# Cross-attention output projection moved to split half-precision matmuls, with per-batch load semaphores for x

A Trainium2 kernel in raw Bass, reviewed for correctness before it was run.

## The reference

~~~python
import numpy as np
import jax
import jax.numpy as jnp
def _softmax(x, axis=-1):
    return jax.nn.softmax(x, axis=axis)
def _gelu(x):
    return jax.nn.gelu(x, approximate=True)
def _silu(x):
    return jax.nn.silu(x)
def _sigmoid(x):
    return jax.nn.sigmoid(x)
def _layernorm(x, axis=-1, eps=1e-05):
    m = jnp.mean(x, axis=axis, keepdims=True)
    v = jnp.var(x, axis=axis, keepdims=True)
    return (x - m) / jnp.sqrt(v + eps)
def _scatter_add(tgt, idx, src, axis=0):
    return tgt.at[idx].add(src)
def _segment_sum(src, seg, n):
    return jax.ops.segment_sum(src, seg, n)
kernel_name = 'mk_decoder_preln_d1_seqx_r8_6e1b73'
def setup_inputs(seed: int=0):
    np.random.seed(seed)
    _w = jnp.asarray
    def _rec_inputs():
        import jax
        import jax.numpy as jnp
        _rk = jax.random.key(seed)
        x = -0.0003929 + 0.9999 * jax.random.normal(jax.random.fold_in(_rk, 1), (8, 128, 512), jnp.float32)
        _lenS = 128 - jax.random.randint(jax.random.fold_in(_rk, 7), (8,), 0, max(1, 128 // 4) + 1, jnp.int32)
        _lenS2 = 128 - jax.random.randint(jax.random.fold_in(_rk, 8), (8,), 0, max(1, 128 // 4) + 1, jnp.int32)
        _ctx_4096P = jax.random.normal(jax.random.fold_in(_rk, 11), (8, 16, 512), jnp.float32)
        _ctx_4096c = jax.random.dirichlet(jax.random.fold_in(_rk, 511), 0.3 * jnp.ones((16,), jnp.float32), (8, 128))
        _ctx_4096t = jnp.einsum('bsk,bkd->bsd', _ctx_4096c, _ctx_4096P)
        _ctx_4096t = _ctx_4096t * jax.lax.rsqrt(jnp.mean(jnp.square(_ctx_4096t)) + 1e-12) * 0.953939
        ctx_4096 = 2.81802e-05 + 1.00001 * (_ctx_4096t + 0.3 * jax.random.normal(jax.random.fold_in(_rk, 611), (8, 128, 512), jnp.float32))
        itok_BxS2_0_2047 = jax.random.randint(jax.random.fold_in(_rk, 12), (8, 128), 0, 256, jnp.int32)
        return (x, ctx_4096, itok_BxS2_0_2047)
    x, ctx_4096, itok_BxS2_0_2047 = _rec_inputs()
    def _L0_attn_setup():
        import jax, jax.numpy as jnp
        import numpy as np
        D_MODEL, N_HEADS, LATENT, ROPE = (512, 128, 64, 64)
        HEAD_DIM = D_MODEL // N_HEADS
        B, S = (2, 128)
        key = jax.random.key(seed)
        ks = jax.random.split(key, 9)
        def w(k, i, o):
            return jax.random.normal(k, (i, o), dtype=jnp.float32) * (1.0 / np.sqrt(i))
        return {'x': jax.random.normal(ks[0], (B, S, D_MODEL), dtype=jnp.float32), 'Wq_down': w(ks[1], D_MODEL, LATENT), 'Wq_up': w(ks[2], LATENT, N_HEADS * HEAD_DIM), 'Wq_rope': w(ks[3], D_MODEL, N_HEADS * ROPE), 'Wkv_down': w(ks[4], D_MODEL, LATENT), 'Wk_up': w(ks[5], LATENT, N_HEADS * HEAD_DIM), 'Wv_up': w(ks[6], LATENT, N_HEADS * HEAD_DIM), 'Wk_rope': w(ks[7], D_MODEL, ROPE), 'Wo': w(ks[8], N_HEADS * HEAD_DIM, D_MODEL)}
    _L0_attn_all = _L0_attn_setup()
    _L0_attn_in = {k: v for k, v in _L0_attn_all.items() if k in ('Wq_down', 'Wq_up', 'Wq_rope', 'Wkv_down', 'Wk_up', 'Wv_up', 'Wk_rope', 'Wo')}
    del _L0_attn_all
    def _L0_xattn_setup():
        import jax, jax.numpy as jnp
        import numpy as np
        HIDDEN = 512
        N_HEADS = 32
        N_KV_HEADS = 8
        HEAD_DIM = HIDDEN // N_HEADS
        N_REP = N_HEADS // N_KV_HEADS
        ROPE_THETA = 10000.0
        B, S = (2, 256)
        def _rotate_half(x):
            x1, x2 = jnp.split(x, 2, axis=-1)
            return jnp.concatenate((-x2, x1), axis=-1)
        def _rope_cos_sin(position_ids):
            inv_freq = 1.0 / ROPE_THETA ** (jnp.arange(0, HEAD_DIM, 2, dtype=jnp.float32) / HEAD_DIM)
            freqs = position_ids[..., None].astype(jnp.float32) * inv_freq
            emb = jnp.concatenate((freqs, freqs), axis=-1)
            return (jnp.cos(emb)[:, None, :, :], jnp.sin(emb)[:, None, :, :])
        key = jax.random.key(seed)
        ks = jax.random.split(key, 9)
        sc = 1.0 / np.sqrt(HIDDEN)
        query = jax.random.normal(ks[0], (B, S, HIDDEN), jnp.float32)
        key_t = jax.random.normal(ks[1], (B, S, HIDDEN), jnp.float32)
        value = jax.random.normal(ks[2], (B, S, HIDDEN), jnp.float32)
        position_ids = jnp.sort(jax.random.randint(ks[3], (B, S), 0, S), axis=-1)
        Wq = jax.random.normal(ks[4], (HIDDEN, N_HEADS * HEAD_DIM), jnp.float32) * sc
        Wk = jax.random.normal(ks[5], (HIDDEN, N_KV_HEADS * HEAD_DIM), jnp.float32) * sc
        Wv = jax.random.normal(ks[6], (HIDDEN, N_KV_HEADS * HEAD_DIM), jnp.float32) * sc
        Wo = jax.random.normal(ks[7], (N_HEADS * HEAD_DIM, HIDDEN), jnp.float32) * sc
        return {'query': query, 'key': key_t, 'value': value, 'position_ids': position_ids, 'Wq': Wq, 'Wk': Wk, 'Wv': Wv, 'Wo': Wo}
    _L0_xattn_all = _L0_xattn_setup()
    _L0_xattn_in = {k: v for k, v in _L0_xattn_all.items() if k in ('Wq', 'Wk', 'Wv', 'Wo')}
    del _L0_xattn_all
    def _L0_ffn_setup():
        import jax, jax.numpy as jnp
        import numpy as np
        B, S, D_IN, D_OUT = (2, 256, 512, 512)
        E, K, R = (8, 2, 16)
        SCALING = 32.0 / 16.0
        key = jax.random.key(seed)
        ks = jax.random.split(key, 6)
        x = jax.random.normal(ks[0], (B, S, D_IN), dtype=jnp.float32)
        gate_w = jax.random.normal(ks[1], (E, D_IN), dtype=jnp.float32) * 0.02
        base_w = jax.random.normal(ks[2], (D_OUT, D_IN), dtype=jnp.float32) * 0.02
        base_b = jax.random.normal(ks[3], (D_OUT,), dtype=jnp.float32) * 0.02
        lora_A = jax.random.normal(ks[4], (E, R, D_IN), dtype=jnp.float32) * 0.02
        lora_B = jax.random.normal(ks[5], (E, D_OUT, R), dtype=jnp.float32) * 0.02
        return {'x': x, 'gate_w': gate_w, 'base_w': base_w, 'base_b': base_b, 'lora_A': lora_A, 'lora_B': lora_B}
    _L0_ffn_all = _L0_ffn_setup()
    _L0_ffn_in = {k: v for k, v in _L0_ffn_all.items() if k in ('gate_w', 'base_w', 'base_b', 'lora_A', 'lora_B')}
    del _L0_ffn_all
    return {'x': x, 'ctx_4096': ctx_4096, 'itok_BxS2_0_2047': itok_BxS2_0_2047, 'L0_attn_Wq_down': _L0_attn_in['Wq_down'], 'L0_attn_Wq_up': _L0_attn_in['Wq_up'], 'L0_attn_Wq_rope': _L0_attn_in['Wq_rope'], 'L0_attn_Wkv_down': _L0_attn_in['Wkv_down'], 'L0_attn_Wk_up': _L0_attn_in['Wk_up'], 'L0_attn_Wv_up': _L0_attn_in['Wv_up'], 'L0_attn_Wk_rope': _L0_attn_in['Wk_rope'], 'L0_attn_Wo': _L0_attn_in['Wo'], 'L0_xattn_Wq': _L0_xattn_in['Wq'], 'L0_xattn_Wk': _L0_xattn_in['Wk'], 'L0_xattn_Wv': _L0_xattn_in['Wv'], 'L0_xattn_Wo': _L0_xattn_in['Wo'], 'L0_ffn_gate_w': _L0_ffn_in['gate_w'], 'L0_ffn_base_w': _L0_ffn_in['base_w'], 'L0_ffn_base_b': _L0_ffn_in['base_b'], 'L0_ffn_lora_A': _L0_ffn_in['lora_A'], 'L0_ffn_lora_B': _L0_ffn_in['lora_B']}
def reference(x, ctx_4096, itok_BxS2_0_2047, L0_attn_Wq_down, L0_attn_Wq_up, L0_attn_Wq_rope, L0_attn_Wkv_down, L0_attn_Wk_up, L0_attn_Wv_up, L0_attn_Wk_rope, L0_attn_Wo, L0_xattn_Wq, L0_xattn_Wk, L0_xattn_Wv, L0_xattn_Wo, L0_ffn_gate_w, L0_ffn_base_w, L0_ffn_base_b, L0_ffn_lora_A, L0_ffn_lora_B):
    import jax
    import jax.numpy as jnp
    def _L0_attn_ref(x, Wq_down, Wq_up, Wq_rope, Wkv_down, Wk_up, Wv_up, Wk_rope, Wo):
        import jax, jax.numpy as jnp
        import numpy as np
        D_MODEL, N_HEADS, LATENT, ROPE = (512, 128, 64, 64)
        HEAD_DIM = D_MODEL // N_HEADS
        B, S = (2, 128)
        b, s, _ = x.shape
        c_q = x @ Wq_down
        c_kv = x @ Wkv_down
        q_c = (c_q @ Wq_up).reshape(b, s, N_HEADS, HEAD_DIM)
        q_r = (x @ Wq_rope).reshape(b, s, N_HEADS, ROPE)
        k_c = (c_kv @ Wk_up).reshape(b, s, N_HEADS, HEAD_DIM)
        v_c = (c_kv @ Wv_up).reshape(b, s, N_HEADS, HEAD_DIM)
        k_r = x @ Wk_rope
        scale = jnp.asarray((HEAD_DIM + ROPE) ** 0.5, x.dtype)
        scores = (jnp.einsum('bqhd,bkhd->bhqk', q_c, k_c) + jnp.einsum('bqhd,bkd->bhqk', q_r, k_r)) / scale
        attn = jax.nn.softmax(scores, axis=-1)
        out = jnp.einsum('bhqk,bkhd->bqhd', attn, v_c)
        out = out.reshape(b, s, N_HEADS * HEAD_DIM)
        return out @ Wo
    def _L0_xattn_ref(query, key, value, position_ids, Wq, Wk, Wv, Wo):
        import jax, jax.numpy as jnp
        import numpy as np
        HIDDEN = 512
        N_HEADS = 32
        N_KV_HEADS = 8
        HEAD_DIM = HIDDEN // N_HEADS
        N_REP = N_HEADS // N_KV_HEADS
        ROPE_THETA = 10000.0
        B, S = (2, 256)
        def _rotate_half(x):
            x1, x2 = jnp.split(x, 2, axis=-1)
            return jnp.concatenate((-x2, x1), axis=-1)
        def _rope_cos_sin(position_ids):
            inv_freq = 1.0 / ROPE_THETA ** (jnp.arange(0, HEAD_DIM, 2, dtype=jnp.float32) / HEAD_DIM)
            freqs = position_ids[..., None].astype(jnp.float32) * inv_freq
            emb = jnp.concatenate((freqs, freqs), axis=-1)
            return (jnp.cos(emb)[:, None, :, :], jnp.sin(emb)[:, None, :, :])
        nb, q_len, _ = query.shape
        q = jnp.einsum('bse,ef->bsf', query, Wq).reshape(nb, q_len, N_HEADS, HEAD_DIM).transpose(0, 2, 1, 3)
        k = jnp.einsum('bse,ef->bsf', key, Wk).reshape(nb, q_len, N_KV_HEADS, HEAD_DIM).transpose(0, 2, 1, 3)
        v = jnp.einsum('bse,ef->bsf', value, Wv).reshape(nb, q_len, N_KV_HEADS, HEAD_DIM).transpose(0, 2, 1, 3)
        cos, sin = _rope_cos_sin(position_ids)
        q = q * cos + _rotate_half(q) * sin
        k = k * cos + _rotate_half(k) * sin
        k = jnp.repeat(k, N_REP, axis=1)
        v = jnp.repeat(v, N_REP, axis=1)
        scale = 1.0 / jnp.sqrt(jnp.asarray(HEAD_DIM, q.dtype))
        scores = jnp.einsum('bhqd,bhkd->bhqk', q, k) * scale
        probs = jax.nn.softmax(scores, axis=-1)
        ctx = jnp.einsum('bhqk,bhkd->bhqd', probs, v)
        ctx = ctx.transpose(0, 2, 1, 3).reshape(nb, q_len, N_HEADS * HEAD_DIM)
        return jnp.einsum('bsf,fe->bse', ctx, Wo)
    def _L0_ffn_ref(x, gate_w, base_w, base_b, lora_A, lora_B):
        import jax, jax.numpy as jnp
        import numpy as np
        B, S, D_IN, D_OUT = (2, 256, 512, 512)
        E, K, R = (8, 2, 16)
        SCALING = 32.0 / 16.0
        gate_logits = jnp.einsum('bsd,ed->bse', x, gate_w)
        weights, selected = jax.lax.top_k(gate_logits, K)
        weights = jax.nn.softmax(weights.astype(jnp.float32), axis=2).astype(x.dtype)
        result = jnp.einsum('bsd,od->bso', x, base_w) + base_b
        w_full = jnp.sum(jax.nn.one_hot(selected, E, dtype=x.dtype) * weights[..., None], axis=2)
        low = jnp.einsum('bsd,erd->ebsr', x, lora_A)
        lora_out = jnp.einsum('ebsr,eor,bse->bso', low, lora_B, w_full)
        result = result + SCALING * lora_out
        return result
    x = x + _L0_attn_ref(_layernorm(x, axis=-1), L0_attn_Wq_down, L0_attn_Wq_up, L0_attn_Wq_rope, L0_attn_Wkv_down, L0_attn_Wk_up, L0_attn_Wv_up, L0_attn_Wk_rope, L0_attn_Wo)
    x = x + _L0_xattn_ref(_layernorm(x, axis=-1), ctx_4096, ctx_4096, itok_BxS2_0_2047, L0_xattn_Wq, L0_xattn_Wk, L0_xattn_Wv, L0_xattn_Wo)
    x = x + _L0_ffn_ref(_layernorm(x, axis=-1), L0_ffn_gate_w, L0_ffn_base_w, L0_ffn_base_b, L0_ffn_lora_A, L0_ffn_lora_B)
    return x
_drawn_inputs = setup_inputs
def setup_inputs(seed=0):
    import zlib
    import numpy as np
    out = dict(_drawn_inputs(seed))
    spreads = {}
    factors = {'L0_ffn_base_b': 3.738}
    for name, (base, spread) in spreads.items():
        noise = np.random.default_rng([zlib.crc32(name.encode()), seed]).standard_normal(out[name].shape)
        drawn = base * np.exp(spread * noise) if base else spread * noise
        out[name] = jnp.asarray(drawn.astype(out[name].dtype))
    for name, factor in factors.items():
        out[name] = (out[name] * factor).astype(out[name].dtype)
    return out
~~~

## The kernel before

This version passed the check below.

Parts that the change does not touch are left out, as marked.

~~~python
import math
from contextlib import ExitStack
import concourse.bass as bass
from concourse import mybir
F32 = mybir.dt.float32
F16 = mybir.dt.float16
I32 = mybir.dt.int32
ALU = mybir.AluOpType
ACT = mybir.ActivationFunctionType
AX = mybir.AxisListType
P = 128
B, S, DM = 8, 128, 512
TOK = B * S
KT = DM // P
HALF = TOK // 2
EPS = 1e-5
WS = 256.0
H, HD, RD, LAT = 128, 4, 64, 64
GH = 4
NG = H // GH
HT = H // KT
GW = GH * RD
CR = 3 * HD
CROW = RD
MROW = RD + GH * CR
MS = 16.0
ATT_SCALE = float(HD + RD) ** -0.5
VC = HD + 1
XH, NKV, XD_, THETA = 32, 8, 16, 10000.0
REP = XH // NKV
HF = XD_ // 2
XT_H = P // XD_
XS = float(XD_) ** -0.5
XVC = XD_ + 1
KW = NKV * XD_
XROW = P // 2
X3 = 3 * XD_
UQ, UC = XT_H // 2, XT_H // 2 + XT_H // REP
NU = B * KT
TWO_PI = (6.28125, 0.0019340515136718750, 1.2556659146e-06)
MAGIC = 1.5 * 2 ** 23
E, R, SCALING = 8, 16, 2.0
AG = E * R + E
def build(nc, x, ctxT, pos, wdkr, wup, wqr, wo, xwq, xwkv, xwo, bw, ag, lb, bb, out):
    es = ExitStack()
    with es:
        def sem(name):
            return es.enter_context(nc.semaphore(name))
# ... lines 49 to 89 left out
        QC = sb("QC", [P, 2, 2, GH, HALF], F16)
        t2_at = top[0]
        QS = sb("QS", [P, 2, 2, GH, HALF], F16)
        KC = sb("KC", [P, 2, TOK], F16)
        KS = sb("KS", [P, TOK], F16)
        pr_at = top[0]
        PR = sb("PR", [P, B, GH * S])
        v_at = top[0]
        V = sb("V", [P, B, H, VC])
        Vg = sb("Vg", [P, 2, B, 32])
        os_at = top[0]
        OS = sb("OS", [P, 2, GH * S])
# ... lines 102 to 118 left out
        CS = sb("CS", [P, 2, TOK], F16)
        assert top[0] <= os_at + 2 * GH * S * 4
        top[0] = end1 - 4 * KT * TOK * 2
        U = sb("U", [P, KT, TOK])
        SU = sb("SU", [P, KT, TOK])
# ... lines 124 to 126 left out
        kvw_h = sb("kvw_h", [P, KT, 2 * KW], F16)
        kvw_l = sb("kvw_l", [P, KT, 2 * KW], F16)
        assert top[0] <= v_at + B * H * VC * 4
        top[0] = end1 - 4 * KT * TOK * 2
        ctx_raw = sb("ctx_raw", [P, KT, TOK])
        CTh = sb("CTh", [P, KT, TOK], F16)
        CTl = sb("CTl", [P, KT, TOK], F16)
        top[0] = phase
        lb_sb = sb("lb_sb", [P, DM])
        bias = sb("bias", [P, DM])
        Wxh = sb("Wxh", [P, KT, DM], F16)
        Wxl = sb("Wxl", [P, KT, DM], F16)
        bwh = sb("bwh", [P, KT, DM], F16)
        bwl = sb("bwl", [P, KT, DM], F16)
        agh = sb("agh", [P, KT, AG], F16)
        agl = sb("agl", [P, KT, AG], F16)
        id16 = sb("id16", [P, P], F16)
        kst = sb("kst", [P, 2, NKV, 2, XROW], F16)
        qst = sb("qst", [P, 2, XH, XROW], F16)
        pn = sb("pn", [P, 3, 2, DM])
        Ah = sb("Ah", [P, 3, 2, KT, S], F16)
        Al = sb("Al", [P, 3, 2, KT, S], F16)
        rt = sb("rt", [P, 2, DM])
        qr = sb("qr", [P, DM])
        KQ = sb("KQ", [P, 2, UC, S], F16)
        xvz = sb("xvz", [P, B, NKV, 32])
        xm = sb("xm", [P, 4, REP])
        XP = sb("XP", [P, 4, REP, S])
        XPT = sb("XPT", [P, 4, REP, S])
        OW = sb("OW", [P, 2 * S])
        rz = sb("rz", [P, XT_H])
        O2 = sb("O2", [P, 2, DM])
        O2T = sb("O2T", [P, 2, KT, S])
        ex = sb("ex", [P, E])
        mx = sb("mx", [P, 1])
        gt = sb("gt", [P, E, E])
        eq = sb("eq", [P, E, E])
        rank = sb("rank", [P, E])
        low = sb("low", [P, 2, AG])
        lowT = sb("lowT", [P, 2, S])
        assert top[0] <= end1 - 4 * KT * TOK * 2
        PS = es.enter_context(nc.psum_tensor("PS", [P, 8, 512], F32))
        PT16 = PS[:, 0, :].bitcast(F16)
        YD = nc.dram_tensor("q_content_parts", [H, CR, TOK], F16, kind="Internal").ap()
        XD = nc.dram_tensor("k_content_parts", [H, CR, TOK], F16, kind="Internal").ap()
        OD = nc.dram_tensor("head_outputs", [NG, GH * VC, GH, B, S], F32, kind="Internal").ap()
        s_x, s_wd, s_up, s_wo = sem("x_in"), sem("wd_in"), sem("up_in"), sem("wo_in")
        s_zero, s_fill, s_id = sem("zeroed"), sem("filled"), sem("ident_ready")
        s_con = sem("constants")
        s_dch, s_pch = sem("dve_chain"), sem("pool_chain")
        s_wdh, s_wds = sem("wd_high"), sem("wd_split")
        s_c, s_ce, s_cl, s_kc = sem("c_ready"), sem("c_high"), sem("c_low"), sem("k_copied")
        s_u, s_uh, s_ul, s_uv = sem("up_ready"), sem("up_high"), sem("up_low"), sem("v_out")
        s_yx = [sem("content_stored0"), sem("content_stored1")]
        s_w = [sem("w_in0"), sem("w_in1")]
        s_ws = sem("w_split")
        s_vg = sem("vg_ready")
        s_q, s_qh, s_ql = sem("q_ready"), sem("q_high"), sem("q_low")
        s_y = [sem("y_in0"), sem("y_in1")]
# ... lines 186 to 196 left out
        s_kv, s_kvo, s_kvr, s_kx = sem("kv_ready"), sem("kv_out"), sem("k_roped"), sem("k_spread")
        s_xh, s_xl = sem("weights_high"), sem("weights_low")
        n_var = [sem(f"var_ready{n}") for n in range(3)]
        n_sd = [sem(f"rstd_ready{n}") for n in range(3)]
        n_xn = [sem(f"normed{n}") for n in range(3)]
        n_tp = [sem(f"normed_turned{n}") for n in range(3)]
        n_th = [sem(f"normed_high{n}") for n in range(3)]
        n_tl = [sem(f"normed_low{n}") for n in range(3)]
        s_xq, s_xqp, s_xqr = sem("xq_ready"), sem("xq_read"), sem("xq_roped")
        s_xvz, s_ow, s_bk = sem("xv_zeros"), sem("xo_copied"), sem("xo_turned")
        s_xqa, s_qst, s_kst = sem("xq_added"), sem("xq_high"), sem("xk_parts")
        s_xt, s_kq = sem("kq_turned"), sem("kq_out")
        s_s, s_xm, s_ex, s_pt = sem("xs_ready"), sem("xmax_ready"), sem("xexp_ready"), sem("pT_ready")
        s_pe = [sem("pT_out0"), sem("pT_out1")]
        s_xo, s_xon = sem("xo_ready"), sem("xo_out")
        s_ot, s_oT, s_o2, s_x2 = sem("oT_ready"), sem("oT_out"), sem("o2_ready"), sem("x2_ready")
        s_xb, s_lg, s_lge, s_ge = sem("bias_added"), sem("low_ready"), sem("logits_out"), sem("low_out")
        s_gx, s_gy = sem("gate_ready"), sem("gate_exp")
        s_lw, s_lt, s_lT, s_f, s_x3 = sem("low_weighted"), sem("lowT_ready"), sem("lowT_out"), sem("ffn_ready"), sem("x3_ready")
        bF = (6, 7)
        EARLY = 6
        FIRST, LAST = -2 * KT, (B + 3) * KT - 3
        bQ, bA, bB, bM, bO = (0, 1), (2, 3), (4, 5), 6, 7
        def base_bank(v):
            return bF[1] if v < B - 2 else 2 + v % 2
        bT = (0, 1, 6, 7)
        block = es.enter_context(nc.Block())
        def latents(CS, KS):
# ... lines 225 to 229 left out
            with eng.Fori(0, (last - first + 1) // 2) as i:
                step(2 * i + first, 1)
                step(2 * i + first + 1, 0)
            for g in after:
                step(g, g % 2)
        @block.sync
        def _(sp):
            sp.dma_start(posi[:], pos).then_inc(s_pos, 16)
            sp.dma_start(kvw_raw[:], xwkv).then_inc(s_kw, 16)
            for k in range(KT):
                sp.dma_start(ctx_raw[:, k], ctxT[:, k]).then_inc(s_ctx[k], 16)
            for b in range(B):
                sp.dma_start(xs[:, b, :], x[b]).then_inc(s_x, 16)
            sp.dma_start(wd_raw[:], wdkr).then_inc(s_wd, 16)
            sp.dma_start(up[:], wup).then_inc(s_up, 16)
            for g in range(2):
                sp.dma_start(Wraw[:, g], wqr[g]).then_inc(s_w[g], 16)
            sp.dma_start(wo_sb[:], wo).then_inc(s_wo, 16)
            sp.dma_start(wx_raw[:], xwq).then_inc(s_wx, 16)
            for t, d in ((xwo_sb, xwo), (bw_raw, bw), (ag_raw, ag)):
                sp.dma_start(t[:], d).then_inc(s_ffn, 16)
            def store(T):
                sp.wait_ge(s_uh, 4 * (T + 1))
                sp.wait_ge(s_ul, 4 * (T + 1))
                for p, (q, k) in enumerate([(0, 2), (0, 3), (1, 2)]):
                    for D, w in ((YD, q), (XD, k)):
                        sp.dma_start(D[HT * T:HT * (T + 1), HD * p:HD * (p + 1), :],
# ... lines 257 to 327 left out
            sp.dma_start(lb_sb[:], lb).then_inc(s_ffn, 16)
            sp.dma_start(bias[:], bb.to_broadcast([P, DM])).then_inc(s_ffn, 16)
            for b in range(B):
                sp.wait_ge(s_x3, b + 1)
                sp.dma_start(out[b], xs[:, b, :]).then_inc(s_out, 16)
            sp.wait_ge(s_out, 16 * B)
        @block.gpsimd
        def _(pool):
# ... lines 336 to 346 left out
            nc.gpsimd.memset(xv[:, :, :, XD_], 1.0)
            nc.gpsimd.memset(wscale[:], WS).then_inc(s_zero, 1)
            for i in range(HF):
                nc.gpsimd.memset(invf[:, i:i + 1], 1.0 / THETA ** (2 * i / XD_))
# ... lines 351 to 356 left out
            def split(g, par):
# ... lines 358 to 360 left out
                scale = wscale[:].to_broadcast([P, KT, GW])
                nc.gpsimd.tensor_tensor(Wh[:, par], Wraw[:, par], scale, ALU.mult).then_inc(s_pch, 1)
                pool.wait_ge(s_pch, 2 * g + 2)
                nc.gpsimd.tensor_tensor(Wraw[:, par], Wraw[:, par], scale, ALU.mult).then_inc(s_pch, 1)
                pool.wait_ge(s_pch, 2 * g + 3)
                nc.gpsimd.tensor_tensor(Wl[:, par], Wraw[:, par], Wh[:, par], ALU.subtract).then_inc(s_ws, 1)
            def values(g, par):
                if not isinstance(g, int) or g >= 2:
# ... lines 369 to 400 left out
            for u in range(FIRST, LAST):
                b, r = (u + 1) // KT, (u + 1) % KT
                if r == 0 and 0 <= b - 2 < B:
                    v = b - 2
                    pool.wait_ge(n_xn[2], v + 1)
                    nc.gpsimd.tensor_tensor(xs[:, v, :], xs[:, v, :], bias[:], ALU.add).then_inc(s_xb, 1)
                if r == 1 and 0 <= b + 1 < B:
                    v = b + 1
# ... lines 409 to 413 left out
                    t1 = rt[:, 1].rearrange("p (h d) -> p h d", d=XD_)
                    nc.gpsimd.tensor_tensor(part[0], t, t1, ALU.add).then_inc(s_qst, 1)
                    nc.gpsimd.tensor_tensor(part[1], t, t1, ALU.add)
                    pool.wait_ge(s_qst, v + 1)
                    pool.wait_ge(s_xqa, v + 1)
                    nc.gpsimd.tensor_tensor(part[2], q, part[0], ALU.subtract).then_inc(s_xqr, 1)
                if r == 2:
                    inverse(1, b + 2)
                if r == 2 and 0 <= b + 2 < B:
# ... lines 423 to 429 left out
                    pool.wait_ge(s_kst, 2 * v + 1)
                    nc.gpsimd.tensor_tensor(part[1], k, part[0], ALU.subtract).then_inc(s_kst, 1)
                if r == 3:
                    inverse(2, b - 1)
        @block.scalar
        def _(act):
            act.wait_ge(s_kw, 16)
            nc.scalar.activation(kvw_h[:], kvw_raw[:], ACT.Copy, scale=WS).then_inc(s_kvh, 1)
            for k in range(KT):
                act.wait_ge(s_ctx[k], 16)
                nc.scalar.activation(CTh[:, k], ctx_raw[:, k], ACT.Copy).then_inc(s_kvh, 1)
            act.wait_ge(s_zero, 4)
            for b in range(B):
                act.wait_ge(s_kv, b + 1)
                kv = PS[:, 4 + b % 2, :].rearrange("p (a h d) -> p a h d", h=NKV, d=XD_)
                nc.scalar.activation(krc[:, b], kv[:, 0], ACT.Copy, scale=1 / WS)
                nc.scalar.activation(xv[:, b, :, 0:XD_], kv[:, 1], ACT.Copy, scale=1 / WS).then_inc(s_kvo, 1)
            act.wait_ge(s_wd, 16)
            nc.scalar.activation(wd_h[:], wd_raw[:], ACT.Copy, scale=WS).then_inc(s_wdh, 1)
            for b in range(B):
                act.wait_ge(n_tp[0], b + 1)
                nc.scalar.activation(XTh[:, :, b * S:(b + 1) * S],
                                     PS[:, bT[b % 4], :].rearrange("p (k s) -> p k s", k=KT), ACT.Copy).then_inc(n_th[0], 1)
            act.wait_ge(s_up, 16)
            nc.scalar.activation(up_h[:], up[:], ACT.Copy, scale=WS).then_inc(s_wdh, 1)
            act.wait_ge(s_red, 1)
            nc.scalar.activation(sincos[:].rearrange("p a b f -> p (a b f)"), red[:].rearrange("p a b f -> p (a b f)"),
                                 ACT.Sin).then_inc(s_sc, 1)
            for n, (to, bank, r, t) in enumerate(latents(CS, KS)):
                act.wait_ge(s_c, (1, 2, 2, 2, 3, 4)[n])
                nc.scalar.activation(to[0:RD, t * HALF:(t + 1) * HALF], PS[r:r + RD, bank, :], ACT.Copy,
                                     scale=1 / WS).then_inc(s_ce, 1)
            for u in range(16):
                act.wait_ge(s_u, u + 1)
                T, w, t = u // 4, u // 2 % 2, u % 2
                nc.scalar.activation(stg[:, 2 * w, T, t * HALF:(t + 1) * HALF], PS[:, bT[u % 4], :],
                                     ACT.Copy, scale=1 / WS).then_inc(s_uh, 1)
            act.wait_ge(s_zero, 5)
            for b in range(B):
                act.wait_ge(s_u, 17 + b)
                nc.scalar.activation(V[:, b, :, 0:HD], PS[:, bT[b % 4], :].rearrange("p (h d) -> p h d", d=HD),
                                     ACT.Copy, scale=1 / WS).then_inc(s_uv, 1)
            act.wait_ge(s_kvr, B)
            def q_high(g, par, c):
                t, p = c // 2, c % 2
                act.wait_ge(s_q, 4 * g + c + 1)
                for h in range(2):
                    nc.scalar.activation(QC[0:RD, par, t, 2 * p + h, :],
                                         PS[RD * h:RD * (h + 1), bQ[c % 2], :], ACT.Copy, scale=1 / WS).then_inc(s_qh, 1)
            def exps(g, b):
                act.wait_ge(s_b, 8 * g + b + 1)
# ... lines 481 to 483 left out
            def o_out(g, t):
                act.wait_ge(s_pv, 2 * g + t + 1)
                if not isinstance(g, int) or g >= 1:
                    act.wait_ge(s_od[t], 64 * g)
                nc.scalar.activation(OS[:, t, :], PS[:, bO, :], ACT.Copy).then_inc(s_oe, 1)
            def step(g, par):
                cur, nxt = not isinstance(g, int) or g >= 0, not isinstance(g, int) or g + 1 < NG
# ... lines 491 to 505 left out
                if nxt:
                    q_high(g + 1, 1 - par, 2)
                if cur:
                    exps(g, 6)
                    exps(g, 7)
                if nxt:
                    q_high(g + 1, 1 - par, 3)
            steps(act, step, 1, 30, [-1, 0], [31])
            o_out(NG - 1, 1)
            act.wait_ge(s_wx, 16)
            act.wait_ge(s_ffn, 48)
            act.wait_ge(s_b, 8 * NG)
            for h, w in ((Wxh, wx_raw), (bwh, bw_raw), (agh, ag_raw)):
                nc.scalar.activation(h[:], w[:], ACT.Copy, scale=WS).then_inc(s_xh, 1)
            def norm_high(n, b, bank, used):
                if 0 <= b < B:
                    act.wait_ge(n_tp[n], b + 1)
                    if b >= 2:
                        act.wait_ge(used, b - 1)
                    nc.scalar.activation(Ah[:, n, b % 2], PS[:, bank, :].rearrange("p (k s) -> p k s", k=KT),
                                         ACT.Copy).then_inc(n_th[n], 1)
            def probs_out(u, h):
                act.wait_ge(s_pt, 2 * u + h + 1)
                if u >= 2:
                    act.wait_ge(s_xo, u - 1)
                nc.scalar.activation(XPT[:, (2 * u + h) % 4].rearrange("p j q -> p (j q)"), PS[:, 4 + h, :],
                                     ACT.Copy).then_inc(s_pe[h], 1)
            def exp_half(n):
                act.wait_ge(s_xm, n + 1)
# ... lines 535 to 540 left out
            def turned_out(u):
                if 0 <= u + 2 < NU:
                    v = u + 2
                    act.wait_ge(s_xt, v + 1)
                    if v >= 2:
                        act.wait_ge(s_s, 2 * (v - 1))
                    nc.scalar.activation(KQ[:, v % 2].rearrange("p c s -> p (c s)"), PT16[:, 0:UC * S], ACT.Copy).then_inc(s_kq, 1)
            for u in range(FIRST, LAST):
                b, r = (u + 1) // KT, (u + 1) % KT
                turned_out(u)
                if r == 1 and 0 <= b - 3 < B:
                    v = b - 3
                    act.wait_ge(s_lt, v + 1)
                    if v >= 2:
                        act.wait_ge(s_f, v - 1)
                    nc.scalar.activation(lowT[:, v % 2], PS[:, 0, 3 * S:], ACT.Copy, scale=WS).then_inc(s_lT, 1)
                if r == 3 and 0 <= b - 2 < B:
                    act.wait_ge(s_gx, b - 1)
                    nc.scalar.activation(ex[:], ex[:], ACT.Exp).then_inc(s_gy, 1)
                if r == 1:
                    norm_high(2, b - 2, bF[0], s_f)
                if r == 2 and 0 <= b - 2 < B:
                    v = b - 2
                    act.wait_ge(s_lg, v + 1)
                    if v >= 2:
                        act.wait_ge(s_lt, v - 1)
                    nc.scalar.activation(low[:, v % 2, :], PS[:, bF[1], 0:AG], ACT.Copy, scale=1 / WS).then_inc(s_ge, 1)
                if r == 2 and 0 <= b - 1 < B:
                    v = b - 1
                    act.wait_ge(s_ot, v + 1)
                    if v >= 2:
                        act.wait_ge(s_o2, v - 1)
                    nc.scalar.activation(O2T[:, v % 2], PS[:, bF[0], :].rearrange("p (k s) -> p k s", k=KT), ACT.Copy
                                         ).then_inc(s_oT, 1)
                if r == 3:
                    norm_high(1, b + 2, bF[0], s_xq)
                if 0 <= u < NU and r % 2 == 1:
                    probs_out(u, 0)
                if 0 <= u - 1 < NU:
                    act.wait_ge(s_xo, u)
                    if u >= 2:
                        act.wait_ge(s_bk, u - 1)
                    nc.scalar.activation(OW[:], PS[:, 1, 0:2 * S], ACT.Copy).then_inc(s_ow, 1)
                if 0 <= u + 1 < NU:
                    exp_half(2 * u + 2)
# ... lines 586 to 589 left out
        @block.vector
        def _(dve):
            chain = [0]
            def link(ins):
                chain[0] += 1
                ins.then_inc(s_dch, 1)
                dve.wait_ge(s_dch, chain[0])
            dve.wait_ge(s_kvh, 1)
            nc.vector.scalar_tensor_tensor(kvw_l[:], kvw_raw[:], WS, kvw_h[:], ALU.mult, ALU.subtract).then_inc(s_kvl, 1)
            for k in range(KT):
                dve.wait_ge(s_kvh, k + 2)
                nc.vector.tensor_tensor(CTl[:, k], ctx_raw[:, k], CTh[:, k], ALU.subtract).then_inc(s_kvl, 1)
            dve.wait_ge(s_x, 16 * B)
            for b in range(B):
                last = nc.vector.bn_stats(stats[:, b, :], xs[:, b, :])
            link(last)
            for b in range(B):
                last = nc.vector.bn_aggr(mv[:, 0, b, :], stats[:, b, :])
            link(last)
            nc.vector.tensor_scalar(rstd[:, 0], mv[:, 0, :, 1], EPS, None, ALU.add).then_inc(n_var[0], 1)
            dve.wait_ge(n_sd[0], 1)
            for b in range(B):
                nc.vector.tensor_scalar(xn[:, b, :], xs[:, b, :], mv[:, 0, b, 0:1], rstd[:, 0, b:b + 1],
                                        ALU.subtract, ALU.mult).then_inc(n_xn[0], 1)
            dve.wait_ge(s_wdh, 1)
            nc.vector.scalar_tensor_tensor(wd_l[:], wd_raw[:], WS, wd_h[:], ALU.mult, ALU.subtract).then_inc(s_wds, 1)
            for b in range(B):
                dve.wait_ge(n_th[0], b + 1)
                sl = slice(b * S, (b + 1) * S)
                nc.vector.tensor_tensor(XTl[:, :, sl], PS[:, bT[b % 4], :].rearrange("p (k s) -> p k s", k=KT),
                                        XTh[:, :, sl], ALU.subtract).then_inc(n_tl[0], 1)
            dve.wait_ge(s_wdh, 2)
            nc.vector.scalar_tensor_tensor(up_l[:], up[:], WS, up_h[:], ALU.mult, ALU.subtract).then_inc(s_wds, 1)
            dve.wait_ge(s_pos, 16)
            dve.wait_ge(s_con, 2)
# ... lines 625 to 653 left out
            for n, (to, bank, r, t) in enumerate(latents(CS, KS)):
                dve.wait_ge(s_ce, n + 1)
                sl = slice(t * HALF, (t + 1) * HALF)
                nc.vector.scalar_tensor_tensor(to[RD:P, sl], PS[r:r + RD, bank, :], 1 / WS, to[0:RD, sl],
                                               ALU.mult, ALU.subtract).then_inc(s_cl, 1)
            for u in range(16):
                dve.wait_ge(s_uh, u + 1)
                T, w, t = u // 4, u // 2 % 2, u % 2
                sl = slice(t * HALF, (t + 1) * HALF)
                nc.vector.scalar_tensor_tensor(stg[:, 2 * w + 1, T, sl], PS[:, bT[u % 4], :], 1 / WS,
                                               stg[:, 2 * w, T, sl], ALU.mult, ALU.subtract).then_inc(s_ul, 1)
            for b in range(B):
                dve.wait_ge(s_kvo, b + 1)
                k = krc[:, b].rearrange("p h d -> p (h d)")
                link(rope(k, krt, NKV, b, cosk, sink))
                nc.vector.tensor_tensor(k, krt[:, 0], krt[:, 1], ALU.add).then_inc(s_kvr, 1)
                dve.wait_ge(s_kvr, b + 1)
            def q_low(g, par, c):
                t, p = c // 2, c % 2
                for h in range(2):
                    dve.wait_ge(s_qh, 8 * g + 2 * c + h + 1)
                    j = 2 * p + h
                    nc.vector.scalar_tensor_tensor(QS[0:RD, par, t, j, :], PS[RD * h:RD * (h + 1), bQ[c % 2], :], 1 / WS,
                                                   QC[0:RD, par, t, j, :], ALU.mult, ALU.subtract).then_inc(s_ql, 1)
            def row_max(g, par, b):
                dve.wait_ge(s_a, 8 * g + b + 1)
# ... lines 680 to 682 left out
            def max_out(g, t):
                dve.wait_ge(s_mt, 2 * g + t + 1)
                if not isinstance(g, int) or g >= 1:
                    dve.wait_ge(s_md[t], 16 * g)
                nc.vector.tensor_scalar(mT[:, t, :], PS[0:16, bM, 0:S], 1 / MS, None, ALU.mult).then_inc(s_me, 1)
            def step(g, par):
                cur, nxt = not isinstance(g, int) or g >= 0, not isinstance(g, int) or g + 1 < NG
# ... lines 690 to 713 left out
            def piece(g, n):
                if isinstance(g, int) and g >= 26:
                    m = 4 * (g - 26) + n
                    normalise(m // B, m % B)
            def normalise(T, b):
                sl = slice(b * S, (b + 1) * S)
                dve.wait_ge(s_ud[T], 32 * GH)
                link(nc.vector.reciprocal(SU[:, T, sl], SU[:, T, sl]))
                nc.vector.tensor_tensor(U[:, T, sl], U[:, T, sl], SU[:, T, sl], ALU.mult).then_inc(s_un, 1)
            steps(dve, step, 1, 24, [-1, 0], [])
            for g in range(25, NG):
                step(g, g % 2)
            for i, (l, w, h) in enumerate(((Wxl, wx_raw, Wxh), (bwl, bw_raw, bwh), (agl, ag_raw, agh))):
                dve.wait_ge(s_xh, i + 1)
                nc.vector.scalar_tensor_tensor(l[:], w[:], WS, h[:], ALU.mult, ALU.subtract).then_inc(s_xl, 1)
            normalise(KT - 1, 0)
            normalise(KT - 1, 1)
            def norm_stats(n, b):
                if 0 <= b < B:
                    link(nc.vector.bn_stats(stats[:, n, :], xs[:, b, :]))
                    link(nc.vector.bn_aggr(mv[:, n, b, :], stats[:, n, :]))
                    nc.vector.tensor_scalar(rstd[:, n, b:b + 1], mv[:, n, b, 1:2], EPS, None, ALU.add).then_inc(n_var[n], 1)
            def norm_rows(n, b):
                if 0 <= b < B:
                    dve.wait_ge(n_sd[n], b + 1)
                    if b >= 2:
                        dve.wait_ge(n_tp[n], b - 1)
                    nc.vector.tensor_scalar(pn[:, n, b % 2], xs[:, b, :], mv[:, n, b, 0:1], rstd[:, n, b:b + 1],
                                            ALU.subtract, ALU.mult).then_inc(n_xn[n], 1)
            def norm_low(n, b, bank):
                if 0 <= b < B:
                    dve.wait_ge(n_th[n], b + 1)
                    nc.vector.tensor_tensor(Al[:, n, b % 2], PS[:, bank, :].rearrange("p (k s) -> p k s", k=KT),
                                            Ah[:, n, b % 2], ALU.subtract).then_inc(n_tl[n], 1)
            def x_max(n):
                dve.wait_ge(s_s, n + 1)
# ... lines 750 to 758 left out
            def x_outputs(u):
                b, t = u // KT, u % KT
                dve.wait_ge(s_bk, u + 1)
                if t == 0 and b >= 2:
                    dve.wait_ge(s_ot, b - 1)
                o = PS[:, 1, 2 * S:4 * S].rearrange("p (i g h c) -> p i g h c", i=2, g=2, h=2)
                link(nc.vector.reciprocal(rz[:].rearrange("p (g i h) -> p i g h", g=2, h=2), o[:, :, :, :, XD_]))
# ... lines 766 to 772 left out
            def gate_first(b):
                dve.wait_ge(s_ge, b + 1)
                lg = low[:, b % 2, E * R:AG]
                link(nc.vector.tensor_reduce(mx[:], lg, AX.X, ALU.max))
                nc.vector.tensor_scalar(ex[:], lg, mx[:], None, ALU.subtract).then_inc(s_gx, 1)
                one, other = lg[:, :, None].to_broadcast([P, E, E]), lg[:, None, :].to_broadcast([P, E, E])
                nc.vector.tensor_tensor(gt[:], other, one, ALU.is_gt)
# ... lines 780 to 783 left out
            def gate_last(b):
# ... lines 785 to 787 left out
                link(nc.vector.reciprocal(mx[:], mx[:]))
                link(nc.vector.tensor_scalar(ex[:], ex[:], mx[:], SCALING, ALU.mult, ALU.mult))
                l = low[:, b % 2, 0:E * R].rearrange("p (e r) -> p e r", r=R)
                nc.vector.tensor_tensor(l, l, ex[:, :, None].to_broadcast([P, E, R]), ALU.mult).then_inc(s_lw, 1)
                dve.wait_ge(s_lw, b + 1)
            def x1(v):
                dve.wait_ge(s_o1, v + 1)
                nc.vector.tensor_tensor(xs[:, v, :], xs[:, v, :], PS[:, v % EARLY, :], ALU.add).then_inc(s_x1, 1)
            x1(0)
            dve.wait_ge(s_x1, 1)
            for u in range(FIRST, LAST):
                b, r = (u + 1) // KT, (u + 1) % KT
                if 0 <= u + 1 < NU:
                    x_max(2 * u + 2)
                if r == 1:
                    norm_low(2, b - 2, bF[0])
                    if 0 <= b - 3 < B:
                        v = b - 3
                        dve.wait_ge(s_f, v + 1)
                        dve.wait_ge(s_xb, v + 1)
                        nc.vector.scalar_tensor_tensor(xs[:, v, :], PS[:, base_bank(v), :], 1 / WS, xs[:, v, :],
                                                       ALU.mult, ALU.add).then_inc(s_x3, 1)
                if r == 3:
                    norm_low(1, b + 2, bF[0])
                if 0 <= u + 1 < NU:
                    x_max(2 * u + 3)
                if r == 3:
                    if 0 <= b - 1 < B:
                        v = b - 1
                        dve.wait_ge(s_o2, v + 1)
                        nc.vector.tensor_tensor(xs[:, v, :], xs[:, v, :], PS[:, bF[1], :], ALU.add).then_inc(s_x2, 1)
                        dve.wait_ge(s_x2, v + 1)
                if 0 <= u < NU and r % 2 == 0:
                    p_turned(2 * u)
                if 0 <= u - 1 < NU:
                    x_outputs(u - 1)
                if r == 0:
                    norm_rows(2, b - 2)
                    if 0 <= b + 1 < B:
                        v = b + 1
                        dve.wait_ge(s_xq, v + 1)
                        if v >= 1:
                            dve.wait_ge(s_xqr, v)
                        rope(PS[:, bF[0], :], rt, XH, v, cosq, sinq).then_inc(s_xqp, 1)
                        dve.wait_ge(s_xqp, v + 1)
                        nc.vector.tensor_tensor(qr[:], rt[:, 0], rt[:, 1], ALU.add).then_inc(s_xqa, 1)
                if r == 1:
                    norm_stats(1, b + 2)
# ... lines 836 to 856 left out
        def _(pe):
            mm = nc.tensor.matmul
            def parts(bank, xh, xl, wh, wl, c0, c1, start=True, stop=True):
                for k in range(KT):
                    for n, (xt, wt) in enumerate([(xh, wh), (xh, wl), (xl, wh)]):
# ... lines 862 to 865 left out
            for b in range(B):
                if b >= 2:
                    pe.wait_ge(s_kvo, b - 1)
                sl = slice(b * S, (b + 1) * S)
                parts(4 + b % 2, CTh[:, :, sl], CTl[:, :, sl], kvw_h, kvw_l, 0, 2 * KW).then_inc(s_kv, 1)
            pe.wait_ge(s_id, 1)
            for b in range(B):
# ... lines 873 to 1000 left out
            def output(v, T):
                if v == 0 or T == KT - 1:
                    pe.wait_ge(s_un, B * (T + 1) if T < KT - 1 else B * T + v + 1)
                last = mm(PS[:, v % EARLY, :], U[:, T, v * S:(v + 1) * S], wo_sb[:, T, :], start=(T == 0), stop=(T == KT - 1))
                if T == KT - 1:
                    last.then_inc(s_o1, 1)
            pe.wait_ge(s_wo, 16)
            spare = {(0, 1): (0, 0), (0, 3): (1, 0), (1, 0): (0, 1), (1, 1): (1, 1),
                     (1, 3): (2, 0), (2, 0): (3, 0), (2, 1): (2, 1), (3, 1): (3, 1)}
            steps(pe, step, 1, 30, [-1, 0], [31])
            weigh(NG - 1, (NG - 1) % 2, 1)
            pe.wait_ge(s_e, 8 * NG)
            for v in range(EARLY):
                for T in range(KT - 1):
                    if (v, T) not in spare.values():
                        output(v, T)
            for v in range(EARLY):
                output(v, KT - 1)
            pe.wait_ge(s_kx, 1)
            pe.wait_ge(s_xvz, 2)
            pe.wait_ge(s_xl, 3)
            pe.wait_ge(s_ffn, 80)
            def base(v):
                parts(base_bank(v), Ah[:, 2, v % 2], Al[:, 2, v % 2], bwh, bwl, 0, DM, stop=False)
            last_read = {}
            def take(bank, sem, value):
                if bank in last_read:
                    pe.wait_ge(*last_read[bank])
                last_read[bank] = (sem, value)
            def turn(u):
                b, t = u // KT, u % KT
                if u >= 1:
                    pe.wait_ge(s_kq, u)
# ... lines 1034 to 1083 left out
            for u in range(FIRST, LAST):
# ... lines 1085 to 1096 left out
                if r == 0:
                    if 0 <= b + 1 < B:
                        v = b + 1
                        pe.wait_ge(n_tl[1], v + 1)
                        take(bF[0], s_xqp, v + 1)
                        parts(bF[0], Ah[:, 1, v % 2], Al[:, 1, v % 2], Wxh, Wxl, 0, DM).then_inc(s_xq, 1)
                if r == 1:
                    if 0 <= b - 3 < B:
                        v = b - 3
                        if v < B - 2:
                            take(bF[1], s_x3, v + 1)
                            base(v)
                        pe.wait_ge(s_lT, v + 1)
                        mm(PS[:, base_bank(v), :], lowT[:, v % 2], lb_sb[:], start=False, stop=True).then_inc(s_f, 1)
                    norm_turn(2, b - 2, bF[0])
                if r == 2:
                    if 0 <= b - 2 < B:
                        v = b - 2
                        pe.wait_ge(n_tl[2], v + 1)
                        take(bF[1], s_ge, v + 1)
                        parts(bF[1], Ah[:, 2, v % 2], Al[:, 2, v % 2], agh, agl, 0, AG).then_inc(s_lg, 1)
                        if v == B - 1:
                            base(v)
                    if 0 <= b - 1 < B:
                        v = b - 1
                        pe.wait_ge(s_xon, KT * (v + 1))
                        take(bF[0], s_oT, v + 1)
                        for k in range(KT):
                            last = nc.tensor.transpose(PS[:, bF[0], k * S:(k + 1) * S], O2[:, v % 2, k * P:(k + 1) * P], ident[:])
                        last.then_inc(s_ot, 1)
                if r == 3:
                    if 0 <= b - 1 < B:
                        v = b - 1
                        pe.wait_ge(s_oT, v + 1)
                        take(bF[1], s_x2, v + 1)
                        for k in range(KT):
                            last = mm(PS[:, bF[1], :], O2T[:, v % 2, k], xwo_sb[:, k, :], start=(k == 0), stop=(k == KT - 1))
                        last.then_inc(s_o2, 1)
                    if b - 2 == B - 2:
                        base(B - 2)
                    norm_turn(1, b + 2, bF[0])
                if u - FIRST - 2 in range(B - EARLY):
                    v = EARLY + u - FIRST - 2
                    pe.wait_ge(s_x1, v - EARLY + 1)
                    for T in range(KT):
                        output(v, T)
                for h in range(2):
                    if 0 <= u < NU:
                        turn_probs(2 * u + h)
                    if 0 <= u + 1 < NU:
                        x_scores(2 * u + 2 + h)
                    if h == 0 and 0 <= u - 1 < NU:
                        x_weigh(u - 1)
def kernel(**inputs):
# ... lines 1151 to 1172 left out
    args = [nc.dram_tensor("in_" + k, v.shape, mybir.dt.from_np(v.dtype), kind="ExternalInput").ap() for k, v in arrays.items()]
    out = nc.dram_tensor("y", (B, S, DM), F32, kind="ExternalOutput").ap()
# ... lines 1175 to 1178 left out
~~~

## The change

The cross-attention output projection ran as fp32 matmuls of `O2T` against `xwo_sb`. The change gives it the form the FFN base projection (`bwh`, `bwl`) already has: weights scaled by `WS` and split into `woh` and `wol`, activations split into `O2h` and `O2l`, three half-precision products accumulated in fp32, and `1 / WS` folded into the residual add. It also gives each batch of x its own load semaphore, so the first `bn_stats` can start before all eight loads have landed.

~~~diff
--- before.py
+++ after.py
@@ -135,8 +135,10 @@
         lb_sb = sb("lb_sb", [P, DM])
         bias = sb("bias", [P, DM])
         Wxh = sb("Wxh", [P, KT, DM], F16)
         Wxl = sb("Wxl", [P, KT, DM], F16)
+        woh = sb("woh", [P, KT, DM], F16)
+        wol = sb("wol", [P, KT, DM], F16)
         bwh = sb("bwh", [P, KT, DM], F16)
         bwl = sb("bwl", [P, KT, DM], F16)
         agh = sb("agh", [P, KT, AG], F16)
         agl = sb("agl", [P, KT, AG], F16)
@@ -155,9 +157,10 @@
         XPT = sb("XPT", [P, 4, REP, S])
         OW = sb("OW", [P, 2 * S])
         rz = sb("rz", [P, XT_H])
         O2 = sb("O2", [P, 2, DM])
-        O2T = sb("O2T", [P, 2, KT, S])
+        O2h = sb("O2h", [P, 2, KT, S], F16)
+        O2l = sb("O2l", [P, 2, KT, S], F16)
         ex = sb("ex", [P, E])
         mx = sb("mx", [P, 1])
         gt = sb("gt", [P, E, E])
         eq = sb("eq", [P, E, E])
@@ -169,9 +172,10 @@
         PT16 = PS[:, 0, :].bitcast(F16)
         YD = nc.dram_tensor("q_content_parts", [H, CR, TOK], F16, kind="Internal").ap()
         XD = nc.dram_tensor("k_content_parts", [H, CR, TOK], F16, kind="Internal").ap()
         OD = nc.dram_tensor("head_outputs", [NG, GH * VC, GH, B, S], F32, kind="Internal").ap()
-        s_x, s_wd, s_up, s_wo = sem("x_in"), sem("wd_in"), sem("up_in"), sem("wo_in")
+        s_x = [sem(f"x_in{b}") for b in range(B)]
+        s_wd, s_up, s_wo = sem("wd_in"), sem("up_in"), sem("wo_in")
         s_zero, s_fill, s_id = sem("zeroed"), sem("filled"), sem("ident_ready")
         s_con = sem("constants")
         s_dch, s_pch = sem("dve_chain"), sem("pool_chain")
         s_wdh, s_wds = sem("wd_high"), sem("wd_split")
@@ -208,9 +212,9 @@
         s_xt, s_kq = sem("kq_turned"), sem("kq_out")
         s_s, s_xm, s_ex, s_pt = sem("xs_ready"), sem("xmax_ready"), sem("xexp_ready"), sem("pT_ready")
         s_pe = [sem("pT_out0"), sem("pT_out1")]
         s_xo, s_xon = sem("xo_ready"), sem("xo_out")
-        s_ot, s_oT, s_o2, s_x2 = sem("oT_ready"), sem("oT_out"), sem("o2_ready"), sem("x2_ready")
+        s_ot, s_oT, s_oTl, s_o2, s_x2 = sem("oT_ready"), sem("oT_high"), sem("oT_low"), sem("o2_ready"), sem("x2_ready")
         s_xb, s_lg, s_lge, s_ge = sem("bias_added"), sem("low_ready"), sem("logits_out"), sem("low_out")
         s_gx, s_gy = sem("gate_ready"), sem("gate_exp")
         s_lw, s_lt, s_lT, s_f, s_x3 = sem("low_weighted"), sem("lowT_ready"), sem("lowT_out"), sem("ffn_ready"), sem("x3_ready")
         bF = (6, 7)
@@ -238,9 +242,9 @@
             sp.dma_start(kvw_raw[:], xwkv).then_inc(s_kw, 16)
             for k in range(KT):
                 sp.dma_start(ctx_raw[:, k], ctxT[:, k]).then_inc(s_ctx[k], 16)
             for b in range(B):
-                sp.dma_start(xs[:, b, :], x[b]).then_inc(s_x, 16)
+                sp.dma_start(xs[:, b, :], x[b]).then_inc(s_x[b], 16)
             sp.dma_start(wd_raw[:], wdkr).then_inc(s_wd, 16)
             sp.dma_start(up[:], wup).then_inc(s_up, 16)
             for g in range(2):
                 sp.dma_start(Wraw[:, g], wqr[g]).then_inc(s_w[g], 16)
@@ -514,9 +518,9 @@
             o_out(NG - 1, 1)
             act.wait_ge(s_wx, 16)
             act.wait_ge(s_ffn, 48)
             act.wait_ge(s_b, 8 * NG)
-            for h, w in ((Wxh, wx_raw), (bwh, bw_raw), (agh, ag_raw)):
+            for h, w in ((Wxh, wx_raw), (woh, xwo_sb), (bwh, bw_raw), (agh, ag_raw)):
                 nc.scalar.activation(h[:], w[:], ACT.Copy, scale=WS).then_inc(s_xh, 1)
             def norm_high(n, b, bank, used):
                 if 0 <= b < B:
                     act.wait_ge(n_tp[n], b + 1)
@@ -569,9 +573,9 @@
                     v = b - 1
                     act.wait_ge(s_ot, v + 1)
                     if v >= 2:
                         act.wait_ge(s_o2, v - 1)
-                    nc.scalar.activation(O2T[:, v % 2], PS[:, bF[0], :].rearrange("p (k s) -> p k s", k=KT), ACT.Copy
+                    nc.scalar.activation(O2h[:, v % 2], PS[:, bF[0], :].rearrange("p (k s) -> p k s", k=KT), ACT.Copy
                                          ).then_inc(s_oT, 1)
                 if r == 3:
                     norm_high(1, b + 2, bF[0], s_xq)
                 if 0 <= u < NU and r % 2 == 1:
@@ -598,10 +602,10 @@
             nc.vector.scalar_tensor_tensor(kvw_l[:], kvw_raw[:], WS, kvw_h[:], ALU.mult, ALU.subtract).then_inc(s_kvl, 1)
             for k in range(KT):
                 dve.wait_ge(s_kvh, k + 2)
                 nc.vector.tensor_tensor(CTl[:, k], ctx_raw[:, k], CTh[:, k], ALU.subtract).then_inc(s_kvl, 1)
-            dve.wait_ge(s_x, 16 * B)
             for b in range(B):
+                dve.wait_ge(s_x[b], 16)
                 last = nc.vector.bn_stats(stats[:, b, :], xs[:, b, :])
             link(last)
             for b in range(B):
                 last = nc.vector.bn_aggr(mv[:, 0, b, :], stats[:, b, :])
@@ -722,9 +726,9 @@
                 nc.vector.tensor_tensor(U[:, T, sl], U[:, T, sl], SU[:, T, sl], ALU.mult).then_inc(s_un, 1)
             steps(dve, step, 1, 24, [-1, 0], [])
             for g in range(25, NG):
                 step(g, g % 2)
-            for i, (l, w, h) in enumerate(((Wxl, wx_raw, Wxh), (bwl, bw_raw, bwh), (agl, ag_raw, agh))):
+            for i, (l, w, h) in enumerate(((Wxl, wx_raw, Wxh), (wol, xwo_sb, woh), (bwl, bw_raw, bwh), (agl, ag_raw, agh))):
                 dve.wait_ge(s_xh, i + 1)
                 nc.vector.scalar_tensor_tensor(l[:], w[:], WS, h[:], ALU.mult, ALU.subtract).then_inc(s_xl, 1)
             normalise(KT - 1, 0)
             normalise(KT - 1, 1)
@@ -806,17 +810,23 @@
                         dve.wait_ge(s_f, v + 1)
                         dve.wait_ge(s_xb, v + 1)
                         nc.vector.scalar_tensor_tensor(xs[:, v, :], PS[:, base_bank(v), :], 1 / WS, xs[:, v, :],
                                                        ALU.mult, ALU.add).then_inc(s_x3, 1)
+                if r == 2 and 0 <= b - 1 < B:
+                    v = b - 1
+                    dve.wait_ge(s_oT, v + 1)
+                    nc.vector.tensor_tensor(O2l[:, v % 2], PS[:, bF[0], :].rearrange("p (k s) -> p k s", k=KT),
+                                            O2h[:, v % 2], ALU.subtract).then_inc(s_oTl, 1)
                 if r == 3:
                     norm_low(1, b + 2, bF[0])
                 if 0 <= u + 1 < NU:
                     x_max(2 * u + 3)
                 if r == 3:
                     if 0 <= b - 1 < B:
                         v = b - 1
                         dve.wait_ge(s_o2, v + 1)
-                        nc.vector.tensor_tensor(xs[:, v, :], xs[:, v, :], PS[:, bF[1], :], ALU.add).then_inc(s_x2, 1)
+                        nc.vector.scalar_tensor_tensor(xs[:, v, :], PS[:, bF[1], :], 1 / WS, xs[:, v, :],
+                                                       ALU.mult, ALU.add).then_inc(s_x2, 1)
                         dve.wait_ge(s_x2, v + 1)
                 if 0 <= u < NU and r % 2 == 0:
                     p_turned(2 * u)
                 if 0 <= u - 1 < NU:
@@ -1017,9 +1027,9 @@
             for v in range(EARLY):
                 output(v, KT - 1)
             pe.wait_ge(s_kx, 1)
             pe.wait_ge(s_xvz, 2)
-            pe.wait_ge(s_xl, 3)
+            pe.wait_ge(s_xl, 4)
             pe.wait_ge(s_ffn, 80)
             def base(v):
                 parts(base_bank(v), Ah[:, 2, v % 2], Al[:, 2, v % 2], bwh, bwl, 0, DM, stop=False)
             last_read = {}
@@ -1119,20 +1129,18 @@
                             base(v)
                     if 0 <= b - 1 < B:
                         v = b - 1
                         pe.wait_ge(s_xon, KT * (v + 1))
-                        take(bF[0], s_oT, v + 1)
+                        take(bF[0], s_oTl, v + 1)
                         for k in range(KT):
                             last = nc.tensor.transpose(PS[:, bF[0], k * S:(k + 1) * S], O2[:, v % 2, k * P:(k + 1) * P], ident[:])
                         last.then_inc(s_ot, 1)
                 if r == 3:
                     if 0 <= b - 1 < B:
                         v = b - 1
-                        pe.wait_ge(s_oT, v + 1)
+                        pe.wait_ge(s_oTl, v + 1)
                         take(bF[1], s_x2, v + 1)
-                        for k in range(KT):
-                            last = mm(PS[:, bF[1], :], O2T[:, v % 2, k], xwo_sb[:, k, :], start=(k == 0), stop=(k == KT - 1))
-                        last.then_inc(s_o2, 1)
+                        parts(bF[1], O2h[:, v % 2], O2l[:, v % 2], woh, wol, 0, DM).then_inc(s_o2, 1)
                     if b - 2 == B - 2:
                         base(B - 2)
                     norm_turn(1, b + 2, bF[0])
                 if u - FIRST - 2 in range(B - EARLY):
~~~

## The check

The check is the build for the chip, then a run in the instruction-level simulator with its race detector on. The run must end, and the outputs must be finite and agree with the reference within bounds. The ways it can end:

A. it passes
B. a data race: two accesses to the same memory (SBUF, PSUM or DRAM) that nothing orders, a PSUM bank conflict among them
C. a semaphore race: a wait that different increments can meet, or an increment or clear that is not ordered with a wait and can change what the wait sees
D. deadlock or hang: instructions wait on each other for ever, whether the build finds the cycle, the simulator stops, or the run times out
E. NaN or inf turns up in an output or on the way
F. wrong values: finite, but they differ from the reference by more than the check allows
G. a read of memory that was never written or still holds another tile's data, or an access out of bounds
H. the build refuses the kernel: no space, an operand or instruction that the hardware rules do not allow, or a check of the builder such as low-precision accumulation
I. the chip stops the program with an error

## The review, before the run

**SBUF layout (least trust).** `woh` and `wol` take 4096 bytes per partition each. `O2h` plus `O2l` take the same 4096 bytes that `O2T` took. The late region therefore grows by 8192 bytes, from about 105.6 KB to 113.8 KB, and every buffer from `bwh` on moves up by 8192. `assert top[0] <= end1 - 4 * KT * TOK * 2` must still hold, and part of the earlier allocation is not shown.

The visible first-phase buffers from `QC` to `OS` sum to 81920 bytes. `XTh`, `XTl`, `Wraw`, `Wh` and `Wl` would add about 32768 if they lie in the same region, giving 114688. That fits narrowly.

The move also puts late buffers over different attention buffers:
- ACT writes `Wxh`, `woh`, `bwh` and `agh` after `o_out(NG - 1, 1)`, which waits for every PV product, and after `act.wait_ge(s_b, 8 * NG)`.
- DVE writes the low halves after `s_xh`, so the same waits cover them.
- The tail (`O2h`, `O2l`, `low`, `lowT`) may now lie on `OS`. Its writers come after DVE's `s_ud` waits in `normalise`. The reload into `U` must follow the store from `OS`.
- `xvz`, `id16` and `kst` depend on Pool waits that are not shown. `xvz` may now cover more of `PR`.

**PSUM bank 6.** PE transposes `O2` at r == 2. ACT reads the bank and increments `s_oT`. DVE waits `s_oT >= v + 1`, reads the bank and increments `s_oTl`. The two reads are serial, as the PSUM page of the Trainium skill requires of two engines on one bank and quadrant. `take(bF[0], s_oTl, v + 1)` makes the next PE write wait for the later reader.

**PSUM bank 7.** `parts(bF[1], ...)` is a closed 12-matmul group that takes the bank with `s_x2`. The `base` and low-rank group of r == 1 closes before it opens. `base(B - 1)` and `base(B - 2)` use banks 3 and 2.

**O2h and O2l reuse.** ACT waits `s_o2 >= v - 1` before it rewrites a slot. DVE has no new wait, but it waited `s_o2 >= v` for batch v - 1 at the previous r == 3, which covers PE's reads for v - 2. PE waits only `s_oTl`. That covers `O2h` too, because DVE waited for ACT first; `n_tl` is already used this way.

**Deadlock.** Take u = 4b + 1.
- PE's transposes need `s_xon >= 4b`, which DVE produces at u = 4b.
- ACT's copy needs those transposes and earlier work only.
- DVE's new wait follows `x_max(2 * u + 2)`. That needs PE's scores of the same trip, which PE issues after the transposes without needing `s_oTl`.
- PE first needs `s_oTl` at u + 1.

No cycle forms. All three engines guard with `0 <= b - 1 < B`, so each semaphore gets eight increments. The last trips, u = 33 and 34, are below `LAST` = 41.

**Counts.** `s_xh` and `s_xl` reach 4. DVE waits 1 to 4 in the same order as ACT, and PE waits 4. `xwo_sb` is among the three loads behind ACT's `s_ffn >= 48`. Eight more semaphores bring the total to roughly 130 by estimate, under the 256 on the core, of which some are reserved.

**x loads.** Each `s_x[b]` has one increment of 16 and one wait of 16 before its `bn_stats`. Later users of `xs` follow DVE. No other visible use of `s_x` remains.

**Operands.** `O2h[:, v % 2]` is `[P, KT, S]` and `woh` is `[P, KT, DM]`, matching the `Ah` and `Wxh` calls. The new DVE subtract has one PSUM input and has `norm_low`'s form. The new residual add has the x3 form.

**Numerics.** The weights have deviation about 0.044, so scaled values are near 11, well inside half range. The dropped low-by-low term is around 2^-22 relative. `1 / WS` is applied once. A routing flip from such an error is very unlikely.

Chances: A 82%, B 6%, C 1%, D 2%, E 1%, F 2%, G 1%, H 4%, I 1%.

Forecast: A

## The result

The version passed the check.

## An earlier try

An earlier version of this change failed with a data race:

~~~text
RaceCondition: Single-core race (core 0)
WRITE(wol_135) without proper synchronization with prior op READ(OS_87) that updates o_stored0 to 2000, but this WRITE only waited on o_stored0 >= 1984. The prior op is SDMA packets on HWDGE queue of SP (qSPDynamicHW) engines 0,1,2,3,4,5,6,7,8,9 (#637 on engine 0).
Prior Instruction I-655 :  SP DMACopy wait:S[o_out]>=63 out=[dt.float32@head_outputs_set+2539520:[[1024, 80], [1, 1], [1, 128]]] in=[dt.float32@OS_87_set:[[1024, 20], [128, 4], [1, 128]]] queue=qSPDynamicHW mode=Copy oob_is_err=True cce_op=AluOpType.bypass single_packet=False ant_dge_precooked=False  update:S[o_stored0]+=16
Current Instruction I-2976 : DVE TensorScalarPtr wait:S[weights_high]>=2 out=[dt.float16@wol_135_set:[[2048, 128], [1, 2048]]] in=[dt.float32@xwo_sb_60_set:[[2048, 128], [1, 2048]], 256, dt.float16@woh_134_set:[[2048, 128], [1, 2048]]] op0=AluOpType.mult reverse0=False op1=AluOpType.subtract reverse1=False apply_transpose=False is_tensor_scalar_addr=False is_scalar_tensor_tensor=True is_tensor_tensor_scan=False negate_second_output=False  update:S[weights_low]++1
~~~

From that version to this one:

~~~diff
--- before.py
+++ after.py
@@ -130,18 +130,20 @@
         top[0] = end1 - 4 * KT * TOK * 2
         ctx_raw = sb("ctx_raw", [P, KT, TOK])
         CTh = sb("CTh", [P, KT, TOK], F16)
         CTl = sb("CTl", [P, KT, TOK], F16)
         top[0] = phase
         lb_sb = sb("lb_sb", [P, DM])
         bias = sb("bias", [P, DM])
         Wxh = sb("Wxh", [P, KT, DM], F16)
         Wxl = sb("Wxl", [P, KT, DM], F16)
+        woh = sb("woh", [P, KT, DM], F16)
+        wol = sb("wol", [P, KT, DM], F16)
         bwh = sb("bwh", [P, KT, DM], F16)
         bwl = sb("bwl", [P, KT, DM], F16)
         agh = sb("agh", [P, KT, AG], F16)
         agl = sb("agl", [P, KT, AG], F16)
         id16 = sb("id16", [P, P], F16)
         kst = sb("kst", [P, 2, NKV, 2, XROW], F16)
         qst = sb("qst", [P, 2, XH, XROW], F16)
         pn = sb("pn", [P, 3, 2, DM])
         Ah = sb("Ah", [P, 3, 2, KT, S], F16)
@@ -152,20 +154,18 @@
         xvz = sb("xvz", [P, B, NKV, 32])
         xm = sb("xm", [P, 4, REP])
         XP = sb("XP", [P, 4, REP, S])
         XPT = sb("XPT", [P, 4, REP, S])
         OW = sb("OW", [P, 2 * S])
         rz = sb("rz", [P, XT_H])
         O2 = sb("O2", [P, 2, DM])
         O2h = sb("O2h", [P, 2, KT, S], F16)
         O2l = sb("O2l", [P, 2, KT, S], F16)
-        woh = sb("woh", [P, KT, DM], F16)
-        wol = sb("wol", [P, KT, DM], F16)
         ex = sb("ex", [P, E])
         mx = sb("mx", [P, 1])
         gt = sb("gt", [P, E, E])
         eq = sb("eq", [P, E, E])
         rank = sb("rank", [P, E])
         low = sb("low", [P, 2, AG])
         lowT = sb("lowT", [P, 2, S])
         assert top[0] <= end1 - 4 * KT * TOK * 2
         PS = es.enter_context(nc.psum_tensor("PS", [P, 8, 512], F32))
~~~

## Why

**What decided it: where the weight halves lie.** The earlier try differs from this version only in the place of `woh` and `wol` in the list of `sb` calls, and it raced: `WRITE(wol_135)` against `READ(OS_87)`.

The reader was SP's store out of `OS`. Its target offset 2539520 is 31 × 81920, so it belongs to group 31, the last one. The write "only waited on o_stored0 >= 1984", and 1984 is 64 × 31. That matches `act.wait_ge(s_od[t], 64 * g)` at g = 31, inherited by DVE through `dve.wait_ge(s_xh, i + 1)`. That wait protects the refilling of `OS`. It says nothing of the store that follows, whose first completion brings the count to 2000.

**Offsets.** Summing the declared sizes from `phase`, and taking `sb` to add no padding, gives these places in bytes:
- Earlier try: `woh` at 102880, `wol` at 106976 to 111072.
- This version: `woh` at 12288, `wol` at 16384 to 20480, and `agl` ends at 30848.
- This version, on the old bytes of `wol`: `O2h` at 106976 and `O2l` at 109024.

So the bytes on which `wol` met `OS` are still used again, but by buffers written later. In DVE's code the low-half loop stands before `normalise(KT - 1, 0)`, which waits `dve.wait_ge(s_ud[T], 32 * GH)` for the reloaded outputs of the last head quarter, group 31 included. In the earlier try `wol` was written before that wait. `O2l` is written after it.

`O2h` is written by ACT after `act.wait_ge(s_ot, v + 1)`. PE's transposes behind that need `s_xon`, which DVE gives after `normalise` (the increment itself is in lines left out). What DVE's loop still writes ahead of the wait (`Wxl`, `wol`, `bwl`, `agl`) lies low in the region.

**Bank 6 and the split pair.** ACT reads the bank and raises `s_oT`; DVE waits for it, subtracts and raises `s_oTl`. PE's `pe.wait_ge(s_oTl, v + 1)` precedes both the products and the next `norm_turn(1, b + 2, bF[0])`. Had PE still waited on `s_oT` in both places, it could have read `O2l` before DVE wrote it (not run).

**Slot reuse.** ACT waits `s_o2 >= v - 1` before it rewrites `O2h`. DVE has no wait of its own for `O2l`, but at the previous r == 3 it waited `s_o2 >= v`, so PE has finished with batch v - 2.

**Loads of x.** Each `s_x[b]` has one load and one wait of 16. One shared semaphore waited on at 16·(b + 1) could have been met by another load's increments (not run).

**Scale.** Weights carry `WS` and the residual add carries one `1 / WS`. Leaving that out would make the projection 256 times too large (not run).

**Not settled.** The start of `OS` is inferred. The two runs fit a start at or above 106976, since `woh` just below was not the write reported. That the reload into `U` follows the store out of `OS`, and that Pool's writes into the shifted `xvz` and `kst` are ordered, rests on the passing run and not on a quoted line.

## On a chip

The pass does not show that the half-precision form or the earlier start on x is faster on a chip; no run shown measures time. Two engines in one PSUM bank and quadrant at the same time would raise an error there, as the Trainium skill's PSUM page states, and around these transposes on bank 6 the code keeps PE, ACT and DVE apart with `s_ot`, `s_oT` and `s_oTl`.

## The review in hindsight

The forecast was right, and the layout was rightly named as the place of least trust. The deciding step was "The tail (`O2h`, `O2l`, `low`, `lowT`) may now lie on `OS`. Its writers come after DVE's `s_ud` waits in `normalise`." The earlier try bears this out: the same bytes raced when their writer stood before that wait.

There is one gap in the argument, though its conclusion held for this version. For the weight halves the review argued that ACT writes after `o_out(NG - 1, 1)` and the `s_b` wait, and that "the same waits cover them" for DVE. Those waits order matrix products and, through `s_od` in `o_out`, the stores up to group 30. They do not cover SP's last stores out of `OS`, and in the earlier try they were not enough. The halves escape those stores here because they end about 30 KB into the region, far below `OS`. The review summed the whole region but did not work out that offset.

The layout paragraph also left the order of ACT's write of `O2h` unspelled: it runs through `s_ot`, PE and `s_xon`, links that the deadlock paragraph gives.

## What to carry to other kernels

When a buffer is added to a region that reuses memory of an earlier phase, compute the new offset of every buffer and list the last readers and writers of the bytes beneath, DMAs included, and check that each new writer waits for them. A wait that guards the refilling of a staging buffer does not cover the store that empties it for the last time. Put buffers written early in the new phase on bytes freed early, and leave the bytes freed last to buffers whose writers already stand behind a wait for that last store.
